# A change to a kernel

A Trainium2 kernel in raw Bass for eight cores. Each change is traced through the code before it is run; then its result is given, and at the end why.

## The inputs

From the reference program:

~~~python
kernel_name = 'mk_prb_d1_jaxref_2048_974eb0'
def setup_inputs(seed: int = 0):
    np.random.seed(seed)
    _w = jnp.asarray
    def _L0_attn_setup():
        import jax, jax.numpy as jnp
        import numpy as np
        NUM_HEADS = 16
        WINDOW = 128
        PERSIST = 16
        key = jax.random.key(seed)
        ks = jax.random.split(key, 6)
        B, S, D, L = (2, 2048, 2048, 512)
        sd = 1.0 / np.sqrt(D)
        sl = 1.0 / np.sqrt(L)
        return {'x': jax.random.normal(ks[0], (B, S, D), dtype=jnp.float32), 'Wq': jax.random.normal(ks[1], (D, D), dtype=jnp.float32) * sd, 'Wkv': jax.random.normal(ks[2], (D, L), dtype=jnp.float32) * sd, 'Wk': jax.random.normal(ks[3], (L, D), dtype=jnp.float32) * sl, 'Wv': jax.random.normal(ks[4], (L, D), dtype=jnp.float32) * sl, 'Wo': jax.random.normal(ks[5], (D, D), dtype=jnp.float32) * sd}
    _L0_attn_in = _L0_attn_setup()
    def _L0_ffn_setup():
        import jax, jax.numpy as jnp
        import numpy as np
        B, S, D, DFF = (4, 4096, 2048, 8192)
        CAPACITY_FACTOR = 0.5
        K = int(CAPACITY_FACTOR * S)
        key = jax.random.key(seed)
        ks = jax.random.split(key, 5)
        hidden_states = jax.random.normal(ks[0], (B, S, D), dtype=jnp.float32)
        router_weight = jax.random.normal(ks[1], (D,), dtype=jnp.float32) * 0.02
        router_bias = jnp.zeros((1,), dtype=jnp.float32)
        w1 = jax.random.normal(ks[2], (D, DFF), dtype=jnp.float32) * (1.0 / np.sqrt(D))
        b1 = jnp.zeros((DFF,), dtype=jnp.float32)
        w2 = jax.random.normal(ks[3], (DFF, D), dtype=jnp.float32) * (1.0 / np.sqrt(DFF))
        b2 = jnp.zeros((D,), dtype=jnp.float32)
        return {'hidden_states': hidden_states, 'router_weight': router_weight, 'router_bias': router_bias, 'w1': w1, 'b1': b1, 'w2': w2, 'b2': b2}
    _L0_ffn_in = _L0_ffn_setup()
    _d = {
        "L0_attn_x": _L0_attn_in["x"],
        "L0_attn_Wq": _L0_attn_in["Wq"],
        "L0_attn_Wkv": _L0_attn_in["Wkv"],
        "L0_attn_Wk": _L0_attn_in["Wk"],
        "L0_attn_Wv": _L0_attn_in["Wv"],
        "L0_attn_Wo": _L0_attn_in["Wo"],
        "L0_ffn_router_weight": _L0_ffn_in["router_weight"],
        "L0_ffn_router_bias": _L0_ffn_in["router_bias"],
        "L0_ffn_w1": _L0_ffn_in["w1"],
        "L0_ffn_b1": _L0_ffn_in["b1"],
        "L0_ffn_w2": _L0_ffn_in["w2"],
        "L0_ffn_b2": _L0_ffn_in["b2"],
    }
    _x0 = _d["L0_attn_x"]
    _d["L0_attn_x"] = jax.random.normal(jax.random.fold_in(jax.random.key(seed), 1), (16, 2048, 2048), dtype=_x0.dtype)
    del _x0
    return _d
~~~

## The kernel

This version passes the check below. Parts that the changes do not touch are left out, as marked.

~~~python
import numpy as np
import ml_dtypes
import concourse.bass as bass
import concourse.mybir as mybir
from concourse.bass_utils import run_bass_kernel_spmd
F32 = mybir.dt.float32
BF16 = mybir.dt.bfloat16
F16 = mybir.dt.float16
AF = mybir.ActivationFunctionType
ALU = mybir.AluOpType
AX = mybir.AxisListType
BF = ml_dtypes.bfloat16
NCORES = 8
BPC = 2
S = 2048
Dm = 2048
DFF = 8192
L = 512
H = 16
HD = 128
PER = 16
BLK = 512
NB = BPC * S // BLK
BPB = S // BLK
NS = BLK // 128
NIT = NS * H
N_IT = NB * NIT
FB = 1024
NFB = BPC * S // FB
FS = FB // 128
NT = BPC * S // 128
SCALE = float(1.0 / np.sqrt(HD))
BIG = 1.0e30
EPS = 1e-5
RT = 8
RS = 12
KS = 6
RB = 6
G_Q, G_KV, G_H = 0, 8, 10
N_GRP = 42
F1_ORDER = [5, 2, 3, 1, 4, 6, 7]
F1_AT = {m: i + 1 for i, m in enumerate(F1_ORDER)}
F1_BANK = {5: 0, 2: 1, 3: 2, 1: 3, 4: 4, 6: 2, 7: 0}
WS_ID = {5: 0, 2: 1, 6: 2, 7: 3, 1: 4}
# ... lines 45 to 47 left out
NG = 4 * NFB
T_WK, T_WV, T_WO = 0, 4, 8
N_TILES = 24
def _build_masks():
    m = np.full((3, 128, 272), BIG, dtype=np.float32)
    r = np.arange(128)[:, None]
    j = np.arange(256)[None, :]
    m[0, :, :256][(j >= 128) & (j <= 128 + r)] = 0.0
    m[1, :, :256][(j <= 15) | ((j >= r + 1) & (j <= r + 128))] = 0.0
    m[2, :, :256][(j >= r + 1) & (j <= r + 128)] = 0.0
    m[2, :, 256:] = 0.0
    return m.astype(BF)
class First:
    def __init__(self):
        self.visits = []
        for pair, alone in (((0, 1), 9), ((2, 3), 3)):
            self.visits += [(n, (pair[0],)) for n in range(alone)]
            self.visits += [(n, pair) for n in range(alone, N_GRP)]
            self.visits += [(n, (pair[1],)) for n in range(alone)]
        self.casts = [n not in [k for k, _ in self.visits[:v]]
                      for v, (n, _) in enumerate(self.visits)]
        self.pos = []
        self.begin, self.end = [], []
        for v, (n, tbs) in enumerate(self.visits):
            self.begin.append(len(self.pos))
            self.pos += [(v, n, tb) for tb in tbs]
            self.end.append(len(self.pos) - 1)
        self.first_of = {}
        self.final_of = {}
        for p, (v, n, tb) in enumerate(self.pos):
            self.first_of.setdefault(tb, p)
            self.final_of[tb] = p
        self.ln_at = {t: t - FS for t in range(FS, 2 * FS)}
        self.ln_at.update({t: 11 + 4 * (t - 2 * FS) for t in range(2 * FS, NT)})
        self.ln_tile = {p: t for t, p in self.ln_at.items()}
        self.ln_load = {}
        for t in range(FS + 6, NT):
            self.ln_load.setdefault(self.ln_at[t] - 3, []).append(t)
        self.w2_at = {72 + 3 * u: u for u in range(32)}
        self.owner = [("set", i) for i in range(3)]
        self.tr_slot, self.slot = {}, {}
        for t in range(FS):
            self.tr_slot[t] = len(self.owner)
            self.owner += [("gate", t), ("tr", t)]
        for p in range(len(self.pos)):
            self.slot[p] = len(self.owner)
            self.owner += [("f1", p, j) for j in range(5)]
            if p in self.ln_tile:
                t = self.ln_tile[p]
                self.tr_slot[t] = len(self.owner)
                self.owner += [("gate", t), ("tr", t)]
    def x_buffer(self, t):
        if t < FS:
            return t
        return (8, 9, 7, 4, 5, 6, 8, 9)[t - FS] if t < 2 * FS else 7
    def x_uses(self, t):
        return [i for i in range(t + 1) if self.x_buffer(i) == self.x_buffer(t)]
    def stored(self, v):
        return sum(self.casts[i] for i in range(v % 2, v + 1, 2))
class Second:
    def __init__(self):
        self.units = []
        self.index = {}
        self.ring = []
# ... lines 112 to 124 left out
    def place(self, n):
        if self.tail <= n < self.tail + 6:
            return RT + n - self.tail
        return (n - 6 if n >= self.tail else n) % RT
    def uses(self, n):
        return [i for i in range(n + 1) if self.place(i) == self.place(n)]
    def tiles(self, p, ids):
        n = len(self.ring)
        if p == NB and n < self.tail:
            self.tail = n
        self.ring += ids
        self.ring_end += [None] * len(ids)
        self.ring_period += [p] * len(ids)
        return n
    def unit(self, key, engine, n):
        g = len(self.units)
        self.units.append(key)
        self.index[key] = g
        self.first_tile[g] = n
        self.n_evac[engine] += 1
        self.evac.append((engine, self.n_evac[engine]))
        return g
    def period(self, p):
        todo = []
        def out(m, subs):
            for sl in range(4):
                n = self.tiles(p, [T_WO + sl * 4 + r for r in range(4)])
                for s in subs:
                    g = self.unit(("wo", m, sl, s), "V", n)
                    todo.append((g, 0, 2))
                    todo.append((g, 1, 2))
                self.ring_end[n:n + 4] = [len(self.units)] * 4
        if 1 <= p < NB:
            out(p - 1, range(NS))
        def keys(m, t):
            n = self.tiles(p, [T_WK + t])
            for j in range(4):
                todo.append((self.unit(("k", m, t * 4 + j), "A", n), 0, 1))
            self.ring_end[n] = len(self.units)
        def values(m, t, subs):
            n = self.tiles(p, [T_WV + t])
            for s in subs:
                todo.append((self.unit(("v", m, t, s), "V", n), 0, 1))
            self.ring_end[n] = len(self.units)
        spans = []
        if p == -1:
            keys(0, 0)
            values(0, 0, range(NS))
        elif p == 0:
            for t in range(1, 4):
                keys(0, t)
                values(0, t, range(NS))
            spans.append((len(todo), 0, 12))
            for t in range(4):
                values(1, t, (0, 1))
            spans.append((len(todo), 12, 2 * H))
            for t in range(4):
                keys(1, t)
            for t in range(4):
                values(1, t, (2, 3))
            spans.append((len(todo), 2 * H, NIT))
        elif p + 1 < NB:
            for t in range(4):
                keys(p + 1, t)
            for t in range(4):
                values(p + 1, t, range(NS))
        if p == NB - 1:
            out(p, (0, 1))
        if p == NB:
            out(p - 1, (2, 3))
        cost = {"wo": 8, "k": 4, "v": 4}
        if 0 <= p < NB:
            self.nslots[p] = NIT
            i = 0
            for upto, begin, end in spans or [(len(todo), 0, NIT)]:
                total = sum(cost[self.units[g][0]] for g, _, _ in todo[i:upto])
                done = 0
                for part in todo[i:upto]:
                    key = self.units[part[0]]
                    c = cost[key[0]]
                    first = 2 * H + 5 if key[:2] == ("wo", p) else 0
                    l = begin + int((done + c / 2) * (end - begin) / total)
                    l = max(first, min(NIT - 1, l))
                    self.parts.setdefault((p, l), []).append(part)
                    done += c
                i = upto
        else:
            first = 0 if p < 0 else 4
            l = first - 1
            for part in todo:
                if part[1] == 0:
                    l += 1
                self.parts.setdefault((p, l), []).append(part)
            self.nslots[p] = l + 2
    def finished(self, slot):
        return [g for g, part, of in self.parts.get(slot, []) if part == of - 1]
def build():
    nc = bass.Bass("TRN2", target_bir_lowering=False)
    F = First()
    P = Second()
    U = P.index
    x_d = nc.dram_tensor("x", [BPC, S, Dm], F32, kind="ExternalInput").ap()
    wq_d = nc.dram_tensor("wq", [Dm, Dm], F32, kind="ExternalInput").ap()
    wkv_d = nc.dram_tensor("wkv", [Dm, L], F32, kind="ExternalInput").ap()
    wk_d = nc.dram_tensor("wk", [L, Dm], F32, kind="ExternalInput").ap()
    wv_d = nc.dram_tensor("wv", [L, Dm], F32, kind="ExternalInput").ap()
    wo_d = nc.dram_tensor("wo", [Dm, Dm], F32, kind="ExternalInput").ap()
    rw_d = nc.dram_tensor("rw", [Dm], F32, kind="ExternalInput").ap()
    rb_d = nc.dram_tensor("rb", [1], F32, kind="ExternalInput").ap()
    w1_d = nc.dram_tensor("w1", [Dm, DFF], F32, kind="ExternalInput").ap()
    b1_d = nc.dram_tensor("b1", [DFF], F32, kind="ExternalInput").ap()
    w2_d = nc.dram_tensor("w2", [DFF, Dm], F32, kind="ExternalInput").ap()
    b2_d = nc.dram_tensor("b2", [Dm], F32, kind="ExternalInput").ap()
    y_d = nc.dram_tensor("y", [BPC, S, Dm], F32, kind="ExternalOutput").ap()
    wt_d = nc.dram_tensor("wt", [N_TILES, 128, 4, 512], BF16).ap()
    w2s_d = nc.dram_tensor("w2s", [4, 7, 2, 2, 128, 4, 512], BF16).ap()
    xnT_d = nc.dram_tensor("xnT_d", [4, 128, 2, 4, 8, 128], F16).ap()
    h_d = nc.dram_tensor("h_d", [NFB, 32, 128, 2048], BF16).ap()
    q_d = nc.dram_tensor("q_d", [NFB, 128, H, 2, BLK], BF16).ap()
    kvl_d = nc.dram_tensor("kvl_d", [NFB, 128, 4, 2, BLK], BF16).ap()
    wr_d = nc.dram_tensor("wr_d", [N_GRP, 128, 2, 8, 256], BF16).ap()
    part_d = nc.dram_tensor("part_d", [NFB, 4, 128, FS, 512], F32).ap()
# ... lines 247 to 250 left out
    def att_source(t):
        if t < T_WV:
            w, r, c = wk_d, 0, t - T_WK
        elif t < T_WO:
            w, r, c = wv_d, 0, t - T_WV
        else:
            w, r, c = wo_d, (t - T_WO) % 4, (t - T_WO) // 4
        return w[r * 512:(r + 1) * 512,
                 c * 512:(c + 1) * 512].rearrange("(c p) n -> p c n", p=128)
    def group_source(n, half):
        if n < G_KV:
            w, c = wq_d, n
        elif n < G_H:
            w, c = wkv_d, n - G_KV
        else:
            w, c = w1_d, n - G_H
        return w[half * 1024:(half + 1) * 1024,
                 c * 256:(c + 1) * 256].rearrange("(c p) n -> p c n", p=128)
    _BASE = 16512
    def A(name, shape, dtype, offset):
        return nc.alloc_sbuf_tensor_at(name, shape, dtype, offset=_BASE + offset)
# ... lines 272 to 294 left out
    xT = [{m: A("xT%d_%d" % (m, j), [128, 4, 8, 128], F16, o_x[j] + 32768 + 8192 * i)
           for i, m in enumerate((6, 1, 4))} for j in range(2)]
    wraw = [A("wraw%d" % j, [128, 2, 8, 256], BF16, o_z + 114688 + 8192 * j) for j in range(2)]
    wsum = [A("wsum%d" % j, [128, 5, 8, 128], BF16, o_z + 131072 + 10240 * j)
# ... lines 299 to 317 left out
    id_f32 = A("id_f32_sb", [128, 128], F32, o_p + 768)
    ring = [A("ring%d" % j, [128, 4, 512], BF16, o_z + 4096 * j) for j in range(RT)]
    kvlatT = [A("kvlatT%d" % j, [128, 4, BLK], BF16, o_z + 32768 + 4096 * j) for j in range(2)]
    qT = [A("qT%d" % j, [128, H, BLK], BF16, o_z + 40960 + 16384 * j) for j in range(2)]
    ring += [A("ring%d" % (RT + j), [128, 4, 512], BF16, o_z + 32768 + 4096 * j)
             for j in range(6)]
    kbuf = A("kbuf", [128, KS, H, 128], BF16, o_z + 81920)
# ... lines 325 to 340 left out
    ps_f = [nc.alloc_psum_tensor("ps%d" % j, [128, 512], F32) for j in range(8)]
    ps_d, ps_s, ps_o = ps_f[0:4], ps_f[4:6], ps_f[6:8]
    def as_bf(ps):
        return ps[:].bitcast(BF16)
    def as_h(ps):
        return ps[:].bitcast(F16)
    def sem(name):
        return nc.alloc_semaphore(name)
# ... lines 349 to 359 left out
    v_ws, t_f1, v_f1, a_f1 = sem("v_ws"), sem("t_f1"), sem("v_f1"), sem("a_f1")
    st_h = [sem("st_h%d" % j) for j in range(2)]
    l_w2, v_w2, a_w2 = sem("l_w2"), sem("v_w2"), sem("a_w2")
    st_w2, c_att = sem("st_w2"), sem("c_att")
# ... lines 364 to 379 left out
    def x_rows(t):
        return x_d[t * 128 // S, t * 128 % S:t * 128 % S + 128, :]
    NPOS = len(F.pos)
    NV = len(F.visits)
    def f1_done(p, m):
        return 7 * p + F1_AT[m]
    A5, A2, A12, A21, A22, A11 = range(1, 7)
    V12, VY, V21, VU, V22, V11 = range(1, 7)
    def f1_event(p, i):
        return 6 * p + i
    def f1_bank(p, m):
        return ps_f[(F.slot[p] + F1_BANK[m]) % 8]
    def tr_bank(t, hf):
        return ps_f[(F.tr_slot[t] + hf) % 8]
# ... lines 394 to 407 left out
    def wait_bank_left(e, b):
        n = len(F.owner)
        wait_slot_free(e, max(i for i in range(n - 8, n) if i % 8 == b))
    def wait_results_stored(e, p):
        for j in range(2):
            e.wait_ge(st_h[j], 16 * len(range(j, p + 1, 2)))
    def wait_rows_loaded(e, t):
        e.wait_ge(l_x[F.x_buffer(t)], 16 * len(F.x_uses(t)))
    def wait_all_base_stored(e):
        for j in range(RB):
            e.wait_ge(st_part[j], 16 * len(range(j, len(P.base), RB)))
    evac_sem = {"V": v_d, "A": a_d}
    def wait_unit_evicted(e, g):
        engine, n = P.evac[g]
        e.wait_ge(evac_sem[engine], n)
    def wait_evicted(e, key):
        wait_unit_evicted(e, U[key])
    def wait_tile(e, n):
        e.wait_ge(l_ring[P.place(n)], 16 * len(P.uses(n)))
    def f2_done(G, st, k):
        return 56 * G + 8 * st + k + 1
    def f2_added(G, st, k):
        uses = [F2_USES[m] for m in F2_ORDER]
        return 80 * G + 8 * sum(uses[:st]) + uses[st] * (k + 1)
    def f2_tile(G, st, D, ch):
        return 28 * G + 4 * st + 2 * D + ch
    S_AT = {7: 1, 1: 2, 6: 3, 2: 4, 5: 5}
    S_BUF = {7: 0, 1: 1, 6: 0, 2: 1, 5: 0}
    T_AT = {6: 1, 3: 2, 1: 3, 4: 4, 7: 5}
    WS_AT = {5: 1, 2: 1, 1: 2, 6: 3, 7: 3}
    B_ADD = [((1, 0), (1, 4), (1, 2)), ((0, 1), (1, 3), (1, 5)),
             ((0, 0), (2, 1), (2, 5)), ((1, 1), (2, 2), (3, 3))]
    def base_n(m, sl, s):
        return P.base.index((m, sl, s // 2))
    def slot_k(n):
        return n % KS
    def window(it):
        t = it // NIT % BPB * NS + it % NIT // H
        return t >= 1, t >= 2
    def pT_part(it):
        return as_bf(ps_o[it % 2])[:, 0:384]
    def out_part(it):
        return ps_o[it % 2][:, 256:384]
    def columns(it):
        back, first = window(it)
        return slice(0 if back else 128, 272 if first else 256)
    def tensor_program(e):
        def setup():
            e.wait_ge(d_id, 48)
            e.wait_ge(d_small, 48)
            e.wait_ge(v_set, 1)
            e.transpose(as_bf(ps_f[0])[:, 0:16], stg_bf[:], id_bf[0:16, 0:16]).then_inc(t_set, 1)
            e.wait_ge(d_b1, 16)
            e.transpose(ps_f[1][:, 0:64], stg_f32[:], id_f32[0:64, 0:64]).then_inc(t_set, 1)
            e.matmul(ps_f[2][:, 0:1], ones_row[:], rb_sb[:], start=True,
                     stop=True).then_inc(t_set, 1)
        def transposes(t):
            e.wait_ge(a_xn, t + 1)
            src = xn0[t % 3] if t < FS else xn
            for hf in range(2):
                a = F.tr_slot[t] + hf
                if a >= 8:
                    wait_slot_free(e, a - 8)
                for c in range(8):
                    i = e.transpose(as_h(tr_bank(t, hf))[:, c * 128:(c + 1) * 128],
                                    src[:, 8 * hf + c, :], id_h[:])
                i.then_inc(t_tr, 1)
        def gate(t):
            e.wait_ge(v_tr, t + 1)
            e.wait_ge(a_tr, t + 1)
            if t == 0:
                e.wait_ge(a_set, 1)
            for c in range(16):
                src = (xr[t // FS][:, t % FS // 4, c // 8, t % 4, c % 8, :] if t < 2 * FS
                       else xnt[:, c // 8, c % 8, :])
                i = e.matmul(tr_bank(t, 0)[:, 0:1], src, rwT[:, c:c + 1],
                             start=(c == 0), stop=(c == 15))
            i.then_inc(t_gate, 1)
        def ffn1(p):
# ... lines 487 to 490 left out
            for m in F1_ORDER:
# ... lines 492 to 497 left out
                if p == F.first_of[tb]:
# ... lines 499 to 503 left out
                    if m in T_AT:
                        e.wait_ge(v_T, 5 * tb + T_AT[m])
                if p == F.begin[v]:
                    if m in (3, 4):
                        e.wait_ge(l_w[v % 2], 32 * (v // 2 + 1))
                    else:
                        e.wait_ge(v_ws, 3 * v + WS_AT[m])
                for c in range(8):
# ... lines 512 to 517 left out
                    i = e.matmul(f1_bank(p, m)[:], w, moving[m][:, :, c, :],
                                 start=(c == 0 and m not in (6, 7)), stop=(c == 7),
                                 skip_group_check=m in (6, 7))
                i.then_inc(t_f1, 1)
                t = F.ln_tile.get(p)
                if t is not None and m == 3:
                    transposes(t)
                if t is not None and m == 6:
                    gate(t)
        def ffn2(G, st):
# ... lines 528 to 531 left out
            for k in range(8):
# ... lines 533 to 537 left out
                elif k < 4:
                    wait_unit_evicted(e, len(P.units) - 4 + (k - len(P.units)) % 4)
                elif k < 6:
                    e.wait_ge(a_exp, N_IT)
# ... lines 542 to 553 left out
                for c in range(8):
# ... lines 555 to 557 left out
                    i = e.matmul(ps_f[k][:], a[:, c, s * 128:(s + 1) * 128],
                                 ring2[tile % RS][:, c % 4, :],
                                 start=(c == 0 and m not in (6, 7) and not bias), stop=(c == 7),
                                 skip_group_check=m in (6, 7))
                i.then_inc(t_f2, 1)
        def dense(g, part, parts):
            key = P.units[g]
            kind, m = key[0], key[1]
            ps, n = ps_d[g % 4], P.first_tile[g]
            if part == 0:
                if g >= 4:
                    wait_unit_evicted(e, g - 4)
                else:
                    wait_bank_left(e, g)
            if kind == "k":
                j = key[2] % 4
                if j == 0:
                    wait_tile(e, n)
                if key[2] == 0:
                    e.wait_ge(l_kvl[m % 2], 16 * (m // 2 + 1))
                for c in range(4):
                    i = e.matmul(ps[:], ring[P.place(n)][:, c, j * 128:(j + 1) * 128],
                                 kvlatT[m % 2][:, c, :], start=(c == 0), stop=(c == 3))
            elif kind == "v":
                s = key[3]
                if s % 2 == 0:
                    wait_tile(e, n)
                if key[2] == 0 and s == 0:
                    e.wait_ge(l_kvl[m % 2], 16 * (m // 2 + 1))
                for c in range(4):
                    i = e.matmul(ps[:], kvlatT[m % 2][:, c, s * 128:(s + 1) * 128],
                                 ring[P.place(n)][:, c, :], start=(c == 0), stop=(c == 3))
            else:
                sl, s = key[2], key[3]
                if sl == 0 and part == 0:
                    e.wait_ge(v_av, m * NIT + (s + 1) * H)
                for c in range(part * 8, part * 8 + 8):
                    if s % 2 == 0 and c % 4 == 0:
                        wait_tile(e, n + c // 4)
                    i = e.matmul(ps[:], qT[m % 2][:, c, s * 128:(s + 1) * 128],
                                 ring[P.place(n + c // 4)][:, c % 4, :],
                                 start=(c == 0), stop=(c == 15))
            if part == parts - 1:
                i.then_inc(t_d, 1)
        def scores(it):
            m, s, h = it // NIT, it % NIT // H, it % H
            b2 = it % 2
            if it % NIT == 0:
                e.wait_ge(l_q[m % 2], 16 * (m // 2 + 1))
            if it < H:
                wait_evicted(e, ("k", 0, h))
            elif it % NIT == 0:
                wait_evicted(e, ("k", m, 15))
            if it % (NIT * BPB) == 2 * H:
                e.wait_ge(v_per, 2 * (m // BPB) + 1)
            if it >= 2:
                e.wait_ge(a_exp, it - 1)
            else:
                wait_bank_left(e, 4 + b2)
            back, first = window(it)
            q = qT[m % 2][:, h, s * 128:(s + 1) * 128]
            a, b = slot_k(m * NS + s + KS - 1), slot_k(m * NS + s)
# ... lines 620 to 623 left out
            else:
                if back:
                    e.matmul(ps[:, 0:128], q, kbuf[:, a, h, :], start=True, stop=True)
                i = e.matmul(ps[:, 128:256], q, kbuf[:, b, h, :], start=True, stop=True)
            if first:
                i = e.matmul(ps[:, 256:272], q, kper[m // BPB][:, h, :],
                             start=True, stop=True)
            i.then_inc(t_sc, 1)
        def transpose_p(it):
# ... lines 633 to 636 left out
            else:
                wait_bank_left(e, 6 + it)
            back, first = window(it)
            pT = pT_part(it)
            for c in [0] * back + [1] + [2] * first:
                i = e.transpose(pT[:, c * 128:(c + 1) * 128],
                                p_sb[b4][:, c * 128:(c + 1) * 128], id_bf[:])
            i.then_inc(t_pT, 1)
        def attend(it):
# ... lines 646 to 652 left out
            e.wait_ge(a_pT, it + 1)
            back, first = window(it)
            p = pT_sb[it % 2]
            hs = slice(h * 128, (h + 1) * 128)
            keys = [vbuf[:, slot_k(m * NS + s + KS - 1), hs], vbuf[:, slot_k(m * NS + s), hs],
                    vper[m // BPB][:, hs]]
            seen = [0] * back + [1] + [2] * first
            for c in seen:
                i = e.matmul(out_part(it), keys[c], p[:, c * 128:(c + 1) * 128],
# ... lines 662 to 671 left out
        for p, l in P.slots:
            it = p * NIT + l
            if 0 <= it < N_IT and p >= 0:
                scores(it)
            for g, part, parts in P.parts.get((p, l), []):
                dense(g, part, parts)
            if 0 <= it - 2 < N_IT and p >= 0:
                transpose_p(it - 2)
# ... lines 680 to 684 left out
    def vector_program(e):
# ... lines 686 to 688 left out
        def norm_stats(t):
            wait_rows_loaded(e, t)
            src = xs[F.x_buffer(t)]
            for k in range(4):
                e.bn_stats(bnst[t % 2][:, k * 6:(k + 1) * 6],
                           src[:, k * 512:(k + 1) * 512]).then_inc(v_bn, 1)
            e.wait_ge(v_bn, 4 * (t + 1))
            e.bn_aggr(mvar[t % 2][:], bnst[t % 2][:]).then_inc(v_mv, 1)
            e.wait_ge(v_mv, t + 1)
            e.tensor_scalar(vareps[:, t:t + 1], mvar[t % 2][:, 1:2], EPS, None,
                            ALU.add).then_inc(v_var, 1)
        def norm_coef(t):
            e.wait_ge(g_rstd, t + 1)
            e.scalar_tensor_tensor(s1c[:, t:t + 1], mvar[t % 2][:, 0:1], -1.0,
                                   rstd[:, t:t + 1], ALU.mult, ALU.mult).then_inc(v_s, 1)
            e.tensor_scalar(s0c[:, t:t + 1], rstd[:, t:t + 1], 1.0, None,
                            ALU.add).then_inc(v_s, 1)
        def evict_tr(t):
            if t < 2 * FS:
                e.wait_ge(t_tr, 2 * t + 1)
                dst = xr[t // FS][:, t % FS // 4, 0, t % 4, :, :]
            else:
                e.wait_ge(t_tr, 2 * t + 2)
                dst = xnt[:, 0, :, :]
            e.tensor_copy(dst, as_h(tr_bank(t, 0)).rearrange("p (c n) -> p c n", n=128)
                          ).then_inc(v_tr, 1)
        def weight_sum(v, i):
            x, out = wraw[v % 2], wsum[v % 2]
            if i == 0:
                e.wait_ge(l_w[v % 2], 32 * (v // 2 + 1))
                if v >= 2:
                    e.wait_ge(t_f1, f1_done(F.end[v - 2], 7))
                e.tensor_tensor(out[:, 0:2].rearrange("q i c n -> q c i n"),
                                x[:, 0].rearrange("q c (i n) -> q c i n", i=2),
# ... lines 723 to 749 left out
        def token_sum(tb, m):
# ... lines 751 to 771 left out
            i.then_inc(v_T, 1)
        def combine(p, step):
            b = p % 2
            psm = {m: f1_bank(p, m) for m in F1_ORDER}
            if step == V12:
                e.wait_ge(t_f1, f1_done(p, 3))
                e.wait_ge(a_f1, f1_event(p, A2))
                i = e.tensor_tensor(psm[2][:], psm[3][:], m5c[:], ALU.add)
            elif step == VY:
                e.wait_ge(t_f1, f1_done(p, 1))
                if p >= 1:
                    e.wait_ge(v_f1, f1_event(p - 1, V22))
                i = e.tensor_tensor(m12[:], psm[1][:], m2c[b][:], ALU.subtract)
            elif step == V21:
                e.wait_ge(t_f1, f1_done(p, 4))
                i = e.tensor_tensor(psm[4][:], psm[4][:], m2c[b][:], ALU.add)
            elif step == VU:
                e.wait_ge(v_f1, f1_event(p, V21))
                i = e.tensor_tensor(m2c[b][:], psm[4][:], m12[:], ALU.add)
            elif step == V22:
                e.wait_ge(t_f1, f1_done(p, 6))
                i = e.tensor_tensor(psm[6][:], psm[6][:], m12[:], ALU.add)
            else:
                e.wait_ge(t_f1, f1_done(p, 7))
                e.wait_ge(v_f1, f1_event(p, VU))
                i = e.tensor_tensor(psm[7][:], m2c[b][:], psm[7][:], ALU.subtract)
# ... lines 798 to 860 left out
        def persist(b):
            sk = slot_k(b * BPB * NS)
            wait_evicted(e, ("k", b * BPB, 15))
            e.tensor_copy(kper[b][:], kbuf[:, sk, :, 0:PER]).then_inc(v_per, 1)
            wait_evicted(e, ("v", b * BPB, 3, NS - 1))
            e.wait_ge(g_zero, 2)
            e.tensor_copy(vper[b][0:PER, :], vbuf[0:PER, sk, :]).then_inc(v_per, 1)
        def mask_max(it):
            m, s = it // NIT, it % NIT // H
            t = (m % BPB) * NS + s
            cols = columns(it)
            ps = ps_s[it % 2]
            e.wait_ge(t_sc, it + 1)
            e.tensor_tensor_reduce(ps[:, cols], ps[:, cols], masks_sb[:, min(t, 2), cols],
                                   1.0, 3.0e38, ALU.add, ALU.min,
                                   negmax[it % 4][:]).then_inc(v_max, 1)
        def invert(it):
            e.wait_ge(a_exp, it + 1)
            e.reciprocal(rinv[it % 4][:], rsum[it % 4][:]).then_inc(v_inv, 1)
        def copy_out(it):
            m, s, h = it // NIT, it % NIT // H, it % H
            e.wait_ge(t_av, it + 1)
            e.tensor_copy(qT[m % 2][:, h, s * 128:(s + 1) * 128],
                          out_part(it)).then_inc(v_av, 1)
        def normalize(it):
            b4 = it % 4
            e.wait_ge(v_inv, it + 1)
            p = p_sb[b4][:, columns(it)]
            e.tensor_scalar(p, p, rinv[b4][:], None, ALU.mult).then_inc(v_p, 1)
        before = []
# ... lines 891 to 911 left out
        def hidden_sum(G, m):
# ... lines 913 to 915 left out
            if m == 7:
# ... lines 917 to 919 left out
                else:
                    e.wait_ge(t_d, len(P.units))
                i = e.tensor_tensor(out, a12, a22, ALU.subtract)
            elif m == 1:
# ... lines 924 to 973 left out
    def scalar_program(e):
        for t in range(1, FS, 2):
            e.dma_start(out=xs[t][:], in_=x_rows(t)).then_inc(l_x[t], 16)
        def setup():
            e.wait_ge(t_set, 1)
            e.copy(rwT[:], as_bf(ps_f[0])[:, 0:16]).then_inc(a_set, 1)
            e.wait_ge(t_set, 2)
            e.copy(b1T[:], ps_f[1][:, 0:64]).then_inc(a_set, 1)
            e.wait_ge(t_set, 3)
            e.activation(out=rbh[:], in_=ps_f[2][:, 0:1], func=AF.Copy,
                         scale=0.5).then_inc(a_set, 1)
# ... lines 985 to 997 left out
        def evict_tr(t):
            e.wait_ge(t_tr, 2 * t + 2)
            dst = (xr[t // FS][:, t % FS // 4, 1, t % 4, :, :] if t < 2 * FS
                   else xnt[:, 1, :, :])
            e.copy(dst, as_h(tr_bank(t, 1)).rearrange("p (c n) -> p c n", n=128)
                   ).then_inc(a_tr, 1)
        def evict_gate(t):
            e.wait_ge(t_gate, t + 1)
            e.copy(tgate[:, t:t + 1], tr_bank(t, 0)[:, 0:1]).then_inc(a_gate, 1)
        def copy_product(p, m):
            e.wait_ge(t_f1, f1_done(p, m))
            if m == 5 and p >= 1:
                e.wait_ge(v_f1, f1_event(p - 1, V12))
            elif m == 2 and p >= 2:
                e.wait_ge(v_f1, f1_event(p - 2, V11))
            dst = m5c if m == 5 else m2c[p % 2]
            e.copy(dst[:], f1_bank(p, m)[:]).then_inc(a_f1, 1)
# ... lines 1015 to 1031 left out
        def copy_w2(u):
            e.wait_ge(l_w2, 32 * (u + 1))
            if u > 0:
                e.wait_ge(st_w2, 16 * u)
            for k in range(2):
                e.copy(w2sum[:, 5 + k].rearrange("q a h n -> q (a h) n"),
                       w2raw[:, k, :, :, k, :].rearrange("q a h n -> q (a h) n")
                       ).then_inc(a_w2, 1)
# ... lines 1040 to 1050 left out
        for p in range(NPOS):
# ... lines 1052 to 1059 left out
            if p in F.w2_at:
                copy_w2(F.w2_at[p])
            result(p, 1, 0)
            result(p, 1, 1)
            if t is not None:
                evict_gate(t)
            result(p, 0, 0)
        e.activation(out=tgate[:], in_=tgate[:], func=AF.Tanh, bias=rbh[:],
                     scale=0.5).then_inc(a_tg, 1)
        def evict(g):
            key = P.units[g]
            m, j = key[1], key[2]
            ps = ps_d[g % 4]
            e.wait_ge(t_d, g + 1)
# ... lines 1074 to 1083 left out
        def exponent(it):
            b4 = it % 4
            e.wait_ge(v_max, it + 1)
            if it >= 4:
                e.wait_ge(t_pT, it - 3)
            cols = columns(it)
            if it < 4:
                e.wait_ge(v_set, 7)
            e.activation(out=p_sb[b4][:, cols], in_=ps_s[it % 2][:, cols], func=AF.Exp,
                         bias=negmax[b4][:], scale=-1.0,
                         accum_out=rsum[b4][:]).then_inc(a_exp, 1)
        def copy_pT(it):
            e.wait_ge(t_pT, it + 1)
            if it >= 2:
                e.wait_ge(t_av, it - 1)
            back, first = window(it)
            cols = slice(0 if back else 128, 384 if first else 256)
            e.copy(pT_sb[it % 2][:, cols], pT_part(it)[:, cols]).then_inc(a_pT, 1)
        before = []
# ... lines 1103 to 1112 left out
        def load_hidden(G):
            if G == 1:
                e.wait_ge(t_av, N_IT)
                wait_all_base_stored(e)
            else:
                e.wait_ge(t_f2, f2_done(G - 2, 6, 7))
                e.wait_ge(v_S, 5 * (G - 1))
            e.dma_start(out=hT[G % 2][:].rearrange("p n i k t -> p n (i k t)"),
                        in_=h_d[G // 4, 8 * (G % 4):8 * (G % 4) + 8].rearrange("n p t -> p n t")
                        ).then_inc(l_hT[G % 2], 16)
        def store_rows(fb, i, sl):
            e.wait_ge(v_f2, f2_added(4 * fb + 3, 5 if i else 6, sl // 2 * 4 + 3))
            row = fb * FB + i * 512
            e.dma_start(out=y_d[row // S, row % S:row % S + 512, sl * 512:(sl + 1) * 512]
                        .rearrange("(s p) n -> p s n", p=128),
                        in_=acc[:, sl, 4 * i:4 * i + 4, :]).then_inc(st_y[4 * i + sl], 16)
# ... lines 1129 to 1135 left out
    def sync_program(e):
        def load_rows(t):
            b, uses = F.x_buffer(t), F.x_uses(t)
            if len(uses) > 1:
                e.wait_ge(a_xn, uses[-2] + 1)
            elif b == 9:
                e.wait_ge(t_set, 2)
            e.dma_start(out=xs[b][:], in_=x_rows(t)).then_inc(l_x[b], 16)
        def store_weights(v):
            e.wait_ge(l_w[v % 2], 32 * (v // 2 + 1))
            e.dma_start(out=wr_d[F.visits[v][0]], in_=wraw[v % 2][:]).then_inc(st_wr[v % 2], 16)
        def store_transposed(t):
            e.wait_ge(v_tr, t + 1)
            e.wait_ge(a_tr, t + 1)
            hf, s = (t - 2 * FS) // 4, t % 4
            e.dma_start(out=xnT_d[hf][:, :, s].rearrange("p h c n -> p h (c n)"),
                        in_=xnt[:].rearrange("p h c n -> p h (c n)")).then_inc(st_xnT, 16)
        def load_tokens(tb):
            e.wait_ge(t_f1, f1_done(F.final_of[tb - 2], 7))
            e.wait_ge(st_xnT, 16 * 2 * FS)
            for hf in range(2):
                e.dma_start(out=xr[tb % 2][:, hf], in_=xnT_d[2 * (tb - 2) + hf]
                            ).then_inc(l_xr[tb % 2], 16)
        def store_w2(u):
            Q, pair, D = u // 8, u % 8 // 2, u % 2
            e.wait_ge(v_w2, 3 * (u + 1))
            e.wait_ge(a_w2, 2 * (u + 1))
            a = pair % 2 * 2
            e.dma_start(out=w2s_d[Q, :, D, pair // 2, :, a:a + 2, :]
                        .rearrange("m p a n -> p m (a n)"),
                        in_=w2sum[:].rearrange("p m a h n -> p m (a h n)")).then_inc(st_w2, 16)
        def store_result(p):
            v, n, tb = F.pos[p]
            e.wait_ge(a_f1, f1_event(p, A11))
            if n >= G_H:
                dst = h_d[tb, n - G_H]
            elif n >= G_KV:
                j = 2 * (n - G_KV)
                dst = kvl_d[tb, :, j:j + 2].rearrange("p i k t -> p (i k t)")
            else:
                dst = q_d[tb, :, 2 * n:2 * n + 2].rearrange("p i k t -> p (i k t)")
            e.dma_start(out=dst, in_=hst[p % 2][:].rearrange("p i k t -> p (i k t)")
                        ).then_inc(st_h[p % 2], 16)
        def load_queries(m):
            if m >= 2:
                e.wait_ge(t_d, U["wo", m - 2, 3, NS - 1] + 1)
            e.dma_start(out=qT[m % 2][:], in_=q_d[m // 2, :, :, m % 2, :]).then_inc(l_q[m % 2], 16)
        def load_latent(m):
            if m >= 2:
                e.wait_ge(t_d, U["v", m - 2, 3, NS - 1] + 1)
            e.dma_start(out=kvlatT[m % 2][:],
                        in_=kvl_d[m // 2, :, :, m % 2, :]).then_inc(l_kvl[m % 2], 16)
        def load_tile(n):
            j, uses = P.place(n), P.uses(n)
            if len(uses) > 1:
                e.wait_ge(t_d, P.ring_end[uses[-2]])
            elif j >= RT:
                e.wait_ge(t_d, U["v", NB - 1, 3, NS - 1] + 1)
                e.wait_ge(t_d, U["wo", NB - 2, 3, NS - 1] + 1)
            e.dma_start(out=ring[j][:], in_=wt_d[P.ring[n]]).then_inc(l_ring[j], 16)
        def begin_attention():
            e.wait_ge(t_f1, f1_done(F.final_of[2], 7))
            wait_results_stored(e, F.final_of[0] + 1)
            e.wait_ge(c_att, 16 * N_TILES)
            load_latent(0)
            load_tile(0)
            load_tile(1)
            load_queries(0)
            for n in range(2, RT):
                load_tile(n)
            load_latent(1)
        e.dma_start(out=id_bf[:], in_=id_bf_d).then_inc(d_id, 16)
        e.dma_start(out=id_h[:], in_=id_h_d).then_inc(d_id, 16)
        for t in range(0, FS, 2):
            load_rows(t)
            if t == 0:
                e.dma_start(out=id_f32[:], in_=id_f32_d).then_inc(d_id, 16)
                e.dma_start(out=stg_f32[:], in_=b1_d.rearrange("(p c) -> p c", c=128)
                            ).then_inc(d_b1, 16)
        e.wait_ge(a_xn, 4)
        for t in range(FS, FS + 6):
            load_rows(t)
        for i in range(3):
            e.dma_start(out=masks_sb[:, i, :], in_=masks_d[i]).then_inc(d_mask, 16)
        for p in range(NPOS):
            if p in F.begin and F.casts[F.begin.index(p)]:
                store_weights(F.begin.index(p))
            for t in F.ln_load.get(p, ()):
                load_rows(t)
            t = F.ln_tile.get(p - 1)
            if t is not None and t >= 2 * FS:
                store_transposed(t)
            if p - 1 in F.w2_at:
                store_w2(F.w2_at[p - 1])
            for tb in (2, 3):
                if p == F.final_of[tb - 2] + 1:
                    load_tokens(tb)
            if p == F.final_of[2] + 1:
                begin_attention()
            if p < NPOS - 1:
                store_result(p)
        store_result(NPOS - 1)
        e.wait_ge(t_f1, f1_done(NPOS - 1, 7))
        load_queries(1)
        def load_operand(n):
            G, i = n // 28, n % 28
            if n >= RS:
                G0, i0 = (n - RS) // 28, (n - RS) % 28
                e.wait_ge(t_f2, f2_done(G0, i0 // 4, i0 // 2 % 2 * 4 + 3))
            st, D, ch = i // 4, i // 2 % 2, i % 2
            e.dma_start(out=ring2[n % RS][:],
                        in_=w2s_d[G % 4, W2_ID[F2_ORDER[st]], D, ch]
                        ).then_inc(l_ring2[n % RS], 16)
        for n in range(RT, len(P.ring)):
            p = P.ring_period[n]
            if p > P.ring_period[n - 1]:
                if p == 1:
# ... lines 1253 to 1257 left out
                if 2 <= p + 1 < NB:
                    load_latent(p + 1)
                if 2 <= p < NB:
                    load_queries(p)
            load_tile(n)
        e.wait_ge(t_av, N_IT)
        for n in range(28 * NG):
# ... lines 1265 to 1267 left out
    def gpsimd_program(e):
# ... lines 1269 to 1273 left out
        def inverse_std(t):
            e.wait_ge(v_var, t + 1)
            e.tensor_tensor(rstd[:, t:t + 1], vareps[:, t:t + 1], mhalf[:],
                            ALU.pow).then_inc(g_rstd, 1)
        def load_group(v):
            n = F.visits[v][0]
            if v >= 2:
                e.wait_ge(v_ws, 3 * (v - 1))
                e.wait_ge(t_f1, f1_done(F.end[v - 2], 4))
                e.wait_ge(st_wr[v % 2], 16 * F.stored(v - 2))
            for half in range(2):
                src = group_source(n, half) if F.casts[v] else wr_d[n][:, half]
                e.dma_start(out=wraw[v % 2][:, half], in_=src).then_inc(l_w[v % 2], 16)
        def load_w2(u):
            if u == 0:
                e.wait_ge(a_xn, 2 * FS)
            else:
                e.wait_ge(v_w2, 3 * u)
                e.wait_ge(a_w2, 2 * u)
            for a in range(2):
                r, c = (u // 2 * 2 + a) * 256, u % 2 * 1024
                e.dma_start(out=w2raw[:, :, a].rearrange("p i h j n -> p i (h j n)"),
                            in_=w2_d[r:r + 256, c:c + 1024].rearrange("(i p) n -> p i n", p=128)
                            ).then_inc(l_w2, 16)
        e.wait_ge(v_set, 2)
        for t in range(FS + 1):
            inverse_std(t)
            if t in (2, 6):
                load_group(t // 4)
        n_cast = 0
        for p in range(NPOS):
            if p + 1 in F.ln_tile and F.ln_tile[p + 1] > FS:
                inverse_std(F.ln_tile[p + 1])
            for v in range(2, NV):
                if F.end[v - 2] == p:
                    load_group(v)
            if p + 3 in F.w2_at:
                load_w2(F.w2_at[p + 3])
            if p >= 83 and p % 3 == 2 and n_cast < N_TILES:
                e.dma_start(out=wt_d[n_cast], in_=att_source(n_cast)).then_inc(c_att, 16)
                n_cast += 1
        e.wait_ge(t_f1, f1_done(NPOS - 1, 7))
        for b in range(BPC):
            e.memset(vper[b][:], 0.0).then_inc(g_zero, 1)
        e.wait_ge(v_f1, f1_event(NPOS - 1, V11))
        e.wait_ge(a_f1, f1_event(NPOS - 1, A11))
        wait_results_stored(e, NPOS - 1)
        def load_base(n):
            m, sl, pr = P.base[n]
            if n >= RB:
                e.wait_ge(st_part[n % RB], 16 * (n // RB))
            r = (m % BPB) * BLK + pr * 256
            e.dma_start(out=base[n % RB][:],
                        in_=x_d[m // BPB, r:r + 256, sl * 512:(sl + 1) * 512]
                        .rearrange("(s p) n -> p s n", p=128)).then_inc(l_base[n % RB], 16)
        def store_part(n):
            m, sl, pr = P.base[n]
            s = m % 2 * NS + pr * 2
            wait_evicted(e, ("wo", m, sl, pr * 2 + 1))
            e.dma_start(out=part_d[m // 2, sl][:, s:s + 2, :],
                        in_=base[n % RB][:]).then_inc(st_part[n % RB], 16)
# ... lines 1335 to 1340 left out
        def load_base2(n):
            fb, b, k = n // 32, n // 8 % 4, n % 8
            (i, j), _, _ = B_ADD[b]
            if n >= 3:
                e.wait_ge(g_base, n - 2)
            else:
                e.wait_ge(a_pT, N_IT)
                e.wait_ge(t_av, N_IT)
            D, u = k // 4, i * 4 + k % 4
            e.dma_start(out=base2[n % 3][:],
                        in_=part_d[fb, 2 * D:2 * D + 2, :, u, j * 256:(j + 1) * 256]
                        .rearrange("l p n -> p l n")).then_inc(l_base2[n % 3], 16)
        def add_base2(n):
            fb, b, k = n // 32, n // 8 % 4, n % 8
            (i, j), (Q, m), _ = B_ADD[b]
            D, u = k // 4, i * 4 + k % 4
            e.wait_ge(l_base2[n % 3], 16 * (n // 3 + 1))
            e.wait_ge(v_f2, f2_added(4 * fb + Q, F2_ORDER.index(m), k))
            out = acc[:, 2 * D:2 * D + 2, u, j * 256:(j + 1) * 256]
            e.tensor_tensor(out, out, base2[n % 3][:], ALU.add).then_inc(g_base, 1)
# ... lines 1361 to 1369 left out
        def _(e):
            tensor_program(e)
        @block.vector
        def _(e):
            vector_program(e)
        @block.scalar
        def _(e):
            scalar_program(e)
        @block.sync
        def _(e):
            sync_program(e)
        @block.gpsimd
        def _(e):
            gpsimd_program(e)
    mybir.codegen_inst_isa_subclasses(nc)
    return nc
_NC_CACHE = {}
def kernel(L0_attn_x, L0_attn_Wq, L0_attn_Wkv, L0_attn_Wk, L0_attn_Wv, L0_attn_Wo,
# ... lines 1388 to 1390 left out
    weights = {
# ... lines 1392 to 1394 left out
        "wv": np.ascontiguousarray(np.asarray(L0_attn_Wv, dtype=np.float32)),
        "wo": np.ascontiguousarray(np.asarray(L0_attn_Wo, dtype=np.float32)),
        "rw": np.ascontiguousarray(np.asarray(L0_ffn_router_weight, dtype=np.float32)),
        "rb": np.ascontiguousarray(np.asarray(L0_ffn_router_bias, dtype=np.float32)),
# ... lines 1399 to 1402 left out
    }
    if "nc" not in _NC_CACHE:
        _NC_CACHE["nc"] = build()
    nc = _NC_CACHE["nc"]
    in_maps = []
    for c in range(NCORES):
        d = {"x": x[c * BPC:(c + 1) * BPC]}
        d.update(weights)
        in_maps.append(d)
    res = run_bass_kernel_spmd(nc, in_maps, core_ids=list(range(NCORES)))
    return np.concatenate([r["y"] for r in res.results], axis=0)
# ... lines 1414 to 1432 left out
~~~

## The check

Each version is built for the chip and then run in the instruction-level simulator with its race detector on. The run must end, and the outputs must be finite and agree with the reference within bounds. A version can fail by a data race, a semaphore race, a deadlock, NaN or inf, wrong values, a read of memory that it has not written, or a refusal by the build. The simulator fills memory that was never written with NaN and refuses most reads of bytes that still belong to an earlier tile.

## Change 1, to the kernel above

~~~diff
--- before.py
+++ after.py
@@ -83,7 +83,8 @@
         self.ln_load = {}
         for t in range(FS + 6, NT):
             self.ln_load.setdefault(self.ln_at[t] - 3, []).append(t)
-        self.w2_at = {72 + 3 * u: u for u in range(32)}
+        self.w2_at = {86 + 5 * u // 2: u for u in range(32)}
+        self.cast_at = [p for p in range(14, 160, 5) if not 72 <= p < 86][:N_TILES]
         self.owner = [("set", i) for i in range(3)]
         self.tr_slot, self.slot = {}, {}
         for t in range(FS):
@@ -151,8 +152,7 @@
                 n = self.tiles(p, [T_WO + sl * 4 + r for r in range(4)])
                 for s in subs:
                     g = self.unit(("wo", m, sl, s), "V", n)
-                    todo.append((g, 0, 2))
-                    todo.append((g, 1, 2))
+                    todo.extend((g, part, 4) for part in range(4))
                 self.ring_end[n:n + 4] = [len(self.units)] * 4
         if 1 <= p < NB:
             out(p - 1, range(NS))
@@ -192,21 +192,15 @@
             out(p, (0, 1))
         if p == NB:
             out(p - 1, (2, 3))
-        cost = {"wo": 8, "k": 4, "v": 4}
         if 0 <= p < NB:
             self.nslots[p] = NIT
             i = 0
             for upto, begin, end in spans or [(len(todo), 0, NIT)]:
-                total = sum(cost[self.units[g][0]] for g, _, _ in todo[i:upto])
-                done = 0
-                for part in todo[i:upto]:
-                    key = self.units[part[0]]
-                    c = cost[key[0]]
-                    first = 2 * H + 5 if key[:2] == ("wo", p) else 0
-                    l = begin + int((done + c / 2) * (end - begin) / total)
+                for done, part in enumerate(todo[i:upto]):
+                    first = 2 * H + 5 if self.units[part[0]][:2] == ("wo", p) else 0
+                    l = begin + int((done + 0.5) * (end - begin) / (upto - i))
                     l = max(first, min(NIT - 1, l))
                     self.parts.setdefault((p, l), []).append(part)
-                    done += c
                 i = upto
         else:
             first = 0 if p < 0 else 4
@@ -591,7 +585,7 @@
                 sl, s = key[2], key[3]
                 if sl == 0 and part == 0:
                     e.wait_ge(v_av, m * NIT + (s + 1) * H)
-                for c in range(part * 8, part * 8 + 8):
+                for c in range(part * 4, part * 4 + 4):
                     if s % 2 == 0 and c % 4 == 0:
                         wait_tile(e, n + c // 4)
                     i = e.matmul(ps[:], qT[m % 2][:, c, s * 128:(s + 1) * 128],
@@ -1193,17 +1187,20 @@
                 e.wait_ge(t_d, U["v", NB - 1, 3, NS - 1] + 1)
                 e.wait_ge(t_d, U["wo", NB - 2, 3, NS - 1] + 1)
             e.dma_start(out=ring[j][:], in_=wt_d[P.ring[n]]).then_inc(l_ring[j], 16)
-        def begin_attention():
-            e.wait_ge(t_f1, f1_done(F.final_of[2], 7))
-            wait_results_stored(e, F.final_of[0] + 1)
-            e.wait_ge(c_att, 16 * N_TILES)
-            load_latent(0)
-            load_tile(0)
-            load_tile(1)
-            load_queries(0)
-            for n in range(2, RT):
-                load_tile(n)
-            load_latent(1)
+        def begin_attention(step):
+            if step == 0:
+                e.wait_ge(t_f1, f1_done(F.final_of[2], 7))
+                wait_results_stored(e, F.final_of[0] + 1)
+                e.wait_ge(c_att, 16 * N_TILES)
+                load_latent(0)
+                for n in range(4):
+                    load_tile(n)
+            elif step == 1:
+                load_queries(0)
+            else:
+                for n in range(4, RT):
+                    load_tile(n)
+                load_latent(1)
         e.dma_start(out=id_bf[:], in_=id_bf_d).then_inc(d_id, 16)
         e.dma_start(out=id_h[:], in_=id_h_d).then_inc(d_id, 16)
         for t in range(0, FS, 2):
@@ -1230,8 +1227,8 @@
             for tb in (2, 3):
                 if p == F.final_of[tb - 2] + 1:
                     load_tokens(tb)
-            if p == F.final_of[2] + 1:
-                begin_attention()
+            if p > F.final_of[2]:
+                begin_attention(p - F.final_of[2] - 1)
             if p < NPOS - 1:
                 store_result(p)
         store_result(NPOS - 1)
@@ -1307,9 +1304,11 @@
             for v in range(2, NV):
                 if F.end[v - 2] == p:
                     load_group(v)
-            if p + 3 in F.w2_at:
-                load_w2(F.w2_at[p + 3])
-            if p >= 83 and p % 3 == 2 and n_cast < N_TILES:
+            if p == 83:
+                load_w2(0)
+            elif p in F.w2_at and F.w2_at[p] + 1 < 32:
+                load_w2(F.w2_at[p] + 1)
+            if p in F.cast_at:
                 e.dma_start(out=wt_d[n_cast], in_=att_source(n_cast)).then_inc(c_att, 16)
                 n_cast += 1
         e.wait_ge(t_f1, f1_done(NPOS - 1, 7))
~~~

### Trace

1. The hunks in order.
 - `First.__init__`: `w2_at` becomes `86 + 5*u//2`, and a new list `cast_at` is added.
 - `Second.period`: an output unit gets four parts instead of two. Slots are spread by part count.
 - `dense`: a "wo" part covers four `c` values. It touches `ps_d`, `qT`, `ring`.
 - `begin_attention(step)`: loads of `kvlatT`, `ring`, `qT` are split over steps, with `l_kvl`, `l_ring`, `l_q`.
 - sync loop: the call is made for every `p > F.final_of[2]`.
 - gpsimd loop: new places for `load_w2` and for the casts that raise `c_att`.

2. Positions. The first pair (0,1) with alone 9 has 9 + 2*33 + 9 = 84 positions. The second, alone 3, has 3 + 2*39 + 3 = 84. `NPOS` is 168, indices 0 to 167. Block 2 alone occupies 84 to 86. Pair visits run from 87 to 164, with block 2 on odd indices, the last being 87 + 2*38 = 163. Block 3 alone is at 165, 166, 167. So `final_of[0]` = 73, `final_of[1]` = 83, `final_of[2]` = 163.

3. Casts. `range(14, 160, 5)` gives 14, 19, ..., 159, thirty values. The filter removes 74, 79, 84, leaving 27. The first 24 are 14 to 69 (12 values) and 89 to 144 (12 values). `n_cast` reaches 24 = `N_TILES`, and `c_att` reaches 384, the value that step 0 waits for. `wt_d` is written only here, once per tile, from inputs, on the queue that may cast. Closed.

4. `w2_at`. For u = 0, 1, 2, 3 it is 86, 88, 91, 93; for u = 16 it is 126; for u = 31 it is 86 + 77 = 163. Gaps are 2 or 3, so the keys are distinct. Does each unit get a load? `load_w2(0)` runs at 83, and at `w2_at[u]` comes `load_w2(u+1)` up to 31. That is 32 loads.

5. Can these loads form a cycle? `load_w2(u+1)` waits `v_w2 >= 3*(u+1)` and `a_w2 >= 2*(u+1)`. Scalar's `copy_w2(u)` runs at position `w2_at[u]` and waits `l_w2 >= 32*(u+1)`, met by a load issued one unit earlier, and `st_w2 >= 16*u`. The sync engine runs `store_w2(u-1)` in iteration `w2_at[u-1]+1`, behind only `store_result` calls up to `w2_at[u-1]-1`. With u = 1 the store is in iteration 87 and the copy at 88. The gpsimd `load_group` calls of the same `p` precede `load_w2`. The last, `store_w2(31)`, is in iteration 164, ahead of `begin_attention`. Vector's share is in `w2_sums`, left out. On the printed lines no cycle appears.

6. Four-part output units. Parts 0..3 cover c = 0..3, 4..7, 8..11, 12..15. `start=(c == 0)` and `stop=(c == 15)` fall once each, and `wait_tile(e, n + c // 4)` falls on c = 0, 4, 8, 12. All parts of one unit stay in order, since `l` grows with `done` and the clamp is monotone. The bank is `ps_d[g % 4]`, guarded at part 0 by `wait_unit_evicted(e, g - 4)`, and other units use other banks or come after. `t_d` rises at `part == parts - 1`. `finished` uses `part == of - 1`. Each holds for 4.

7. Do slots move before their data? Period 7 has 16*4 parts of `out(6)` and 8*4 of `out(7, (0, 1))`, 96 in all. Part 64 lands at int(64.5*64/96) = 43, above the floor 37. k and v units still have one part of weight one against four per output unit; the old costs were 4 against 2*8 per unit, the same ratio. In period 1 there are 64 + 16 + 16 = 96 parts, so k begins at 43 and the last v at int(95.5*64/96) = 63. For p = 8 the `l` counter moves only at part 0, so all four parts share a slot. Closed.

8. The split calls. `if p > F.final_of[2]: begin_attention(p - F.final_of[2] - 1)`. At p = 164 step is 0, at 165 step 1, at 166 step 2, at 167 step 3. Does a step 3 exist? The branches are `if step == 0`, `elif step == 1`, `else`. Step 3 takes the `else`, as step 2 did. So tiles 4 to 7 and `load_latent(1)` are issued twice.

9. Is the second round held by anything? For `load_tile(4)`, `P.place(4)` = 4 (`tail` is the first tile of period 8, far beyond) and `uses` = [4], so `len(uses) > 1` is false, and `j >= RT` is false. There is no wait. `load_latent(1)` has m = 1 and no wait. Between the two rounds stands only `store_result(166)`, which waits for `a_f1` of position 166. No wait on `l_ring` or `l_kvl` lies between them on the sync engine.

10. Same bytes? Both DMAs of tile 4 write all of `ring[4]` and both latent DMAs write all of `kvlatT[1]`. They share a queue, but the Trainium skill's DMA page says that two DMAs on one engine and queue are not ordered in their writes and that only the completion semaphore orders them. Two unordered writes of one buffer follow on every schedule. That the data are equal does not order them.

11. The readers. Tile 4's reader waits `l_ring[4] >= 16`, a count that either DMA alone supplies. Later the tile 12 load follows `t_d >= P.ring_end[4]`, which orders it after the reader. Its reader waits 16*2 = 32, which the first two DMAs already reach. So tile 12 can be read before it lands. `l_kvl[1]` has the same surplus count: block 3 waits 32, already met after the duplicate. The surplus is also a semaphore fault and, through a tile such as 12, could give wrong values, but it comes after the writes of step 10.

12. Step 0 itself: `ring[0]` to `ring[3]` are loaded at 164 behind the same three waits as before, and `qT[0]` at 165 is later than before. Tensor waits on `l_q[0]` for it. No finding there.

13. Weighing. Schedules, casts and w2 timing close. The certain fault is the repeated `else` branch at p = 167: DMAs write `ring[4]` to `ring[7]` and `kvlatT[1]` again with nothing ordering them behind those of p = 166. The surplus `l_ring` and `l_kvl` counts rank second, since the second writes are issued before those readers' waits matter. The forecast is a data race.

Verdict before the run: it fails with a data race (chance of passing: 4 in 100).

### Result

The version failed with a data race.

~~~text
RaceCondition: Single-core race (core 0)
WRITE(ring4_106) without proper synchronization with prior op WRITE(ring4_106) that updates l_ring4 to 16, but this WRITE only waited on l_ring4 >= 0. Both are SDMA packets (numbered per (queue, engine) ring, over the whole run, in the order their producers registered them): prior is packets on HWDGE queue of SP (qSPDynamicHW) engines 0,1,2,3,4,5,6,7,8,9,10,11,12,13,14,15 (#301 on engine 0); current is packets on HWDGE queue of SP (qSPDynamicHW) engines 0,1,2,3,4,5,6,7,8,9,10,11,12,13,14,15 (#307 on engine 0): same ring (engine 0), but no packet from #301 up to (not including) #307 carries DMB [cut]
Prior Instruction I-50331 :  SP DMACopy out=[dt.bfloat16@ring4_106_set:[[2048, 128], [1, 2048]]] in=[dt.bfloat16@wt_set+524288:[[2048, 128], [1, 2048]]] queue=qSPDynamicHW mode=Copy oob_is_err=True cce_op=AluOpType.bypass single_packet=False ant_dge_precooked=True  update:S[l_ring4]+=16
Current Instruction I-50338 :  SP DMACopy out=[dt.bfloat16@ring4_106_set:[[2048, 128], [1, 2048]]] in=[dt.bfloat16@wt_set+524288:[[2048, 128], [1, 2048]]] queue=qSPDynamicHW mode=Copy oob_is_err=True cce_op=AluOpType.bypass single_packet=False ant_dge_precooked=True  update:S[l_ring4]+=16
~~~

## Trying a fix

Steps 8 to 10 found it: I-50331 (#301) and I-50338 (#307) are the `load_tile(4)` DMAs of positions 166 and 167. The message is cut after "DMB". The repair must confine the `else` branch to step 2, where all other loads are still issued once.

~~~diff
--- before.py
+++ after.py
@@ -1198,5 +1198,5 @@
             elif step == 1:
                 load_queries(0)
-            else:
+            elif step == 2:
                 for n in range(4, RT):
                     load_tile(n)
~~~

Step 3 at position 167 now issues nothing, so tiles 4 to 7 and `load_latent(1)` are each loaded once and `l_ring` and `l_kvl` regain the counts that their readers expect. No wait is added. The remaining risk is a fault hidden behind this one: the new `w2_at` gaps of two positions meet the left-out `w2_sums`, and four-part output units meet left-out eviction lines. The printed waits give no sign of either. Chance of passing: 86 in 100.

The patched version passed the check.

The patch removes only the duplicate loads, so its pass bears out the cause; the patched version was not run on a chip. The patch cures the fault: step 3 issues nothing, no wait is added, and the split of `begin_attention` stays. It gives up no overlap. The calling `if` could instead have been limited to three positions. The forecast names left-out lines as a remaining risk only, and the cause rests on none.

## Why change 1 failed

The deciding rule is the message's, and the Trainium skill's DMA page agrees: one queue does not order two DMAs' writes; the completion semaphore does. Before the change, `if p == F.final_of[2] + 1:` made a single call, so every first load of a place was issued once.

The two writes carry equal bytes, but a chip can still be harmed through the surplus counts of step 11: the reader of tile 12 can pass before its data land. That was not run.

The trace in hindsight. Steps 8 to 10 decided it, and the message confirms their pair. Step 5 is false in "behind only `store_result` calls up to `w2_at[u-1]-1`": iteration `w2_at[u-1]` already issued its own `store_result`, so the bound is `w2_at[u-1]`, and other sync work, such as `store_weights`, stands ahead as well. For u = 1 the store in iteration 87 stands behind `store_result(86)` and still precedes the copy at 88. Step 5 also rests in part on `w2_sums`, left out. The other counts hold: 168 positions, 24 casts, 32 loads, 96 parts. The second fault, in step 11, follows from the code, but the failing run stopped before it; the patched version lacks it, because each load is issued once. Its pass supports the closings of steps 3 to 7 and 12 in the simulator only.

To carry over. When a one-time load block is split into steps driven by a loop index, count the trips to the loop's last index and check that a final `else` cannot run again. A repeated DMA leaves its semaphore one load ahead of the counts that its readers wait for, and unless its issue is ordered after the first one's completion, as by a wait, its writes are also unordered against the first one's.
